# A change to a kernel

A Trainium2 kernel in raw Bass. Each change is traced through the code before it is run; then its result is given, and at the end why.

## The reference

~~~python
import numpy as np
import jax
import jax.numpy as jnp
def _softmax(x, axis=-1):
    return jax.nn.softmax(x, axis=axis)
def _gelu(x):
    return jax.nn.gelu(x, approximate=True)
def _silu(x):
    return jax.nn.silu(x)
def _sigmoid(x):
    return jax.nn.sigmoid(x)
def _layernorm(x, axis=-1, eps=1e-05):
    m = jnp.mean(x, axis=axis, keepdims=True)
    v = jnp.var(x, axis=axis, keepdims=True)
    return (x - m) / jnp.sqrt(v + eps)
def _scatter_add(tgt, idx, src, axis=0):
    return tgt.at[idx].add(src)
def _segment_sum(src, seg, n):
    return jax.ops.segment_sum(src, seg, n)
kernel_name = 'mk_conv_attn_hybrid_d2_conv_nchw256_r2_53d833'
def setup_inputs(seed: int=0):
    np.random.seed(seed)
    _w = jnp.asarray
    def _rec_inputs():
        import jax
        import jax.numpy as jnp
        _gk = jax.random.key(seed)
        x = -0.0002928 + 1 * jax.random.normal(jax.random.fold_in(_gk, 1), (4, 128, 32, 32), jnp.float32)
        return x
    x = _rec_inputs()
    def _L0_conv_setup():
        import jax, jax.numpy as jnp
        import numpy as np
        N, C, H, W = (4, 128, 32, 32)
        C_EMBED = C // 2
        key = jax.random.key(seed)
        k1, k2, k3, k4 = jax.random.split(key, 4)
        x = jax.random.normal(k1, (N, C, H, W), dtype=jnp.float32)
        theta_w = jax.random.normal(k2, (C_EMBED, C), dtype=jnp.float32) * 0.01
        phi_w = jax.random.normal(k3, (C_EMBED, C), dtype=jnp.float32) * 0.01
        proj_w = jax.random.normal(k4, (C, C), dtype=jnp.float32) * 0.01
        return {'x': x, 'theta_w': theta_w, 'phi_w': phi_w, 'proj_w': proj_w}
    _L0_conv_all = _L0_conv_setup()
    _L0_conv_in = {k: v for k, v in _L0_conv_all.items() if k in ('theta_w', 'phi_w', 'proj_w')}
    del _L0_conv_all
    def _L1_attn_setup():
        import jax, jax.numpy as jnp
        import numpy as np
        D = 128
        key = jax.random.key(seed)
        ks = jax.random.split(key, 7)
        B, N = (4, 2048)
        s = 1.0 / np.sqrt(D)
        return {'x': jax.random.normal(ks[0], (B, N, D), dtype=jnp.float32), 'Wk': jax.random.normal(ks[1], (D, D), dtype=jnp.float32) * s, 'bk': jax.random.normal(ks[2], (D,), dtype=jnp.float32) * 0.01, 'Wq': jax.random.normal(ks[3], (D, D), dtype=jnp.float32) * s, 'bq': jax.random.normal(ks[4], (D,), dtype=jnp.float32) * 0.01, 'Wv': jax.random.normal(ks[5], (D, D), dtype=jnp.float32) * s, 'bv': jax.random.normal(ks[6], (D,), dtype=jnp.float32) * 0.01}
    _L1_attn_all = _L1_attn_setup()
    _L1_attn_in = {k: v for k, v in _L1_attn_all.items() if k in ('Wk', 'bk', 'Wq', 'bq', 'Wv', 'bv')}
    del _L1_attn_all
    def _L1_ffn_setup():
        import jax, jax.numpy as jnp
        import numpy as np
        TOP_K = 2
        key = jax.random.key(seed)
        ks = jax.random.split(key, 4)
        B, L, D, H, E = (8, 2048, 128, 512, 8)
        s = 0.02
        return {'x': jax.random.normal(ks[0], (B, L, D), jnp.float32), 'Wg': jax.random.normal(ks[1], (D, E), jnp.float32) * s, 'bg': jnp.zeros((E,), jnp.float32), 'W1': jax.random.normal(ks[2], (E, D, H), jnp.float32) * s, 'b1': jnp.zeros((E, H), jnp.float32), 'W2': jax.random.normal(ks[3], (E, H, D), jnp.float32) * s, 'b2': jnp.zeros((E, D), jnp.float32)}
    _L1_ffn_all = _L1_ffn_setup()
    _L1_ffn_in = {k: v for k, v in _L1_ffn_all.items() if k in ('Wg', 'bg', 'W1', 'b1', 'W2', 'b2')}
    del _L1_ffn_all
    return {'x': x, 'L0_conv_theta_w': _L0_conv_in['theta_w'], 'L0_conv_phi_w': _L0_conv_in['phi_w'], 'L0_conv_proj_w': _L0_conv_in['proj_w'], 'L1_attn_Wk': _L1_attn_in['Wk'], 'L1_attn_bk': _L1_attn_in['bk'], 'L1_attn_Wq': _L1_attn_in['Wq'], 'L1_attn_bq': _L1_attn_in['bq'], 'L1_attn_Wv': _L1_attn_in['Wv'], 'L1_attn_bv': _L1_attn_in['bv'], 'L1_ffn_Wg': _L1_ffn_in['Wg'], 'L1_ffn_bg': _L1_ffn_in['bg'], 'L1_ffn_W1': _L1_ffn_in['W1'], 'L1_ffn_b1': _L1_ffn_in['b1'], 'L1_ffn_W2': _L1_ffn_in['W2'], 'L1_ffn_b2': _L1_ffn_in['b2']}
def reference(x, L0_conv_theta_w, L0_conv_phi_w, L0_conv_proj_w, L1_attn_Wk, L1_attn_bk, L1_attn_Wq, L1_attn_bq, L1_attn_Wv, L1_attn_bv, L1_ffn_Wg, L1_ffn_bg, L1_ffn_W1, L1_ffn_b1, L1_ffn_W2, L1_ffn_b2):
    import jax
    import jax.numpy as jnp
    def _L0_conv_ref(x, theta_w, phi_w, proj_w):
        import jax, jax.numpy as jnp
        import numpy as np
        N, C, H, W = (4, 128, 32, 32)
        C_EMBED = C // 2
        n, c, h, w = x.shape
        s = h * w
        xf = x.reshape(n, c, s)
        theta = jnp.einsum('ec,ncs->nse', theta_w, xf)
        phi = jnp.einsum('ec,ncs->nes', phi_w, xf)
        scale = jnp.sqrt(jnp.float32(theta_w.shape[0]))
        f = jnp.einsum('nse,net->nst', theta, phi) / scale
        f = jax.nn.softmax(f, axis=-1)
        y = jnp.einsum('nst,nct->ncs', f, xf)
        res = jnp.einsum('oc,ncs->nos', proj_w, y)
        return x + res.reshape(n, c, h, w)
    def _L1_attn_ref(x, Wk, bk, Wq, bq, Wv, bv):
        import jax, jax.numpy as jnp
        import numpy as np
        D = 128
        keys = jnp.einsum('bnd,de->bne', x, Wk) + bk
        queries = jnp.einsum('bnd,de->bne', x, Wq) + bq
        values = jnp.einsum('bnd,de->bne', x, Wv) + bv
        scale = 1.0 / jnp.sqrt(jnp.float32(D))
        scores = jnp.einsum('bqd,bkd->bqk', queries, keys) * scale
        attn = jax.nn.softmax(scores, axis=-1)
        out = jnp.einsum('bqk,bkd->bqd', attn, values)
        return out
    def _L1_ffn_ref(x, Wg, bg, W1, b1, W2, b2):
        import jax, jax.numpy as jnp
        import numpy as np
        TOP_K = 2
        B, L, D = x.shape
        E = W1.shape[0]
        xf = x.reshape(-1, D)
        gate_logits = xf @ Wg + bg
        top_w, top_i = jax.lax.top_k(gate_logits, TOP_K)
        top_w = jax.nn.softmax(top_w, axis=-1)
        w_dense = jnp.sum(jax.nn.one_hot(top_i, E, dtype=xf.dtype) * top_w[..., None], axis=1)
        out = jnp.zeros_like(xf)
        for e in range(E):
            h = jax.nn.gelu(xf @ W1[e] + b1[e], approximate=False)
            out = out + w_dense[:, e:e + 1] * (h @ W2[e] + b2[e])
        return out.reshape(B, L, D)
    def _gn(v, G=32, eps=1e-05):
        B_, C_, H_, W_ = v.shape
        g = v.reshape(B_, G, C_ // G, H_, W_)
        m = jnp.mean(g, axis=(2, 3, 4), keepdims=True)
        s = jnp.var(g, axis=(2, 3, 4), keepdims=True)
        return ((g - m) / jnp.sqrt(s + eps)).reshape(v.shape)
    def _ln_c(v, eps=1e-06):
        m = jnp.mean(v, axis=1, keepdims=True)
        s = jnp.var(v, axis=1, keepdims=True)
        return (v - m) / jnp.sqrt(s + eps)
    def _ln_t(v, eps=1e-05):
        m = jnp.mean(v, axis=-1, keepdims=True)
        s = jnp.var(v, axis=-1, keepdims=True)
        return (v - m) / jnp.sqrt(s + eps)
    def _to_tokens(v):
        B_, C_, H_, W_ = v.shape
        return v.reshape(B_, C_, H_ * W_).transpose(0, 2, 1)
    def _from_tokens(t, like):
        B_, C_, H_, W_ = like.shape
        return t.transpose(0, 2, 1).reshape(B_, C_, H_, W_)
    x = _L0_conv_ref(x, L0_conv_theta_w, L0_conv_phi_w, L0_conv_proj_w)
    t = _to_tokens(x)
    t = t + _L1_attn_ref(_ln_t(t), L1_attn_Wk, L1_attn_bk, L1_attn_Wq, L1_attn_bq, L1_attn_Wv, L1_attn_bv)
    t = t + _L1_ffn_ref(_ln_t(t), L1_ffn_Wg, L1_ffn_bg, L1_ffn_W1, L1_ffn_b1, L1_ffn_W2, L1_ffn_b2)
    x = _from_tokens(t, x)
    return x
_drawn_inputs = setup_inputs
def setup_inputs(seed=0):
    import zlib
    import numpy as np
    out = dict(_drawn_inputs(seed))
    spreads = {'L1_ffn_bg': (0.0, 0.1), 'L1_ffn_b1': (0.0, 0.458), 'L1_ffn_b2': (0.0, 0.1)}
    factors = {'L0_conv_theta_w': 8.0,
     'L0_conv_phi_w': 8.0,
     'L0_conv_proj_w': 8.0,
     'L1_attn_bk': 64.0,
     'L1_attn_bq': 34.342,
     'L1_attn_bv': 4.368}
    for name, (base, spread) in spreads.items():
        noise = np.random.default_rng([zlib.crc32(name.encode()), seed]).standard_normal(out[name].shape)
        drawn = base * np.exp(spread * noise) if base else spread * noise
        out[name] = jnp.asarray(drawn.astype(out[name].dtype))
    for name, factor in factors.items():
        out[name] = (out[name] * factor).astype(out[name].dtype)
    return out
~~~

## The kernel

This version passes the check below. Parts that the changes do not touch are left out, as marked.

~~~python
import math
from contextlib import ExitStack
import concourse.bass as bass
from concourse import mybir
F32 = mybir.dt.float32
F16 = mybir.dt.float16
BF16 = mybir.dt.bfloat16
I32 = mybir.dt.int32
U32 = mybir.dt.uint32
ALU = mybir.AluOpType
ACT = mybir.ActivationFunctionType
AX = mybir.AxisListType
P = 128
B = 4
S = 1024
T = S // P
TT = B * T
PAIRS = T // 2
UNITS = 2 * B
# ... lines 20 to 22 left out
WS = 64.0
HALF = 512
VW = P + 1
# ... lines 26 to 28 left out
E = 8
HID = 512
HC = HID // P
TR = 2 * P
CAP = TT * P + TR
CT = CAP // TR
MT = TT * P // TR
FIRST = 8
SECOND = 8
# ... lines 38 to 44 stand in the diff
def build(nc, x, theta_w, phi_w, proj_w, Wk, bk, Wq, bq, Wv, bv, Wg, bg, W1, b1, W2, b2, out):
    ds = bass.ds
    with ExitStack() as ctx:
        def sb(name, shape, dt):
            return ctx.enter_context(nc.sbuf_tensor(name, shape, dt))
# ... lines 50 to 53 left out
        X = sb("X", [P, B, S], F32)
        X16 = sb("X16", [P, 2, S], F16)
        X16h, X16l = (X16[:, j] for j in range(2))
# ... lines 57 to 62 stand in the diff
        VL = sb("VL", [P, 4, T, P], F16)
        EH = sb("EH", [P, 2, T, S], F16)
        EL = sb("EL", [P, 2, T, S], F16)
        E32 = sb("E32", [P, 2, S], F32)
        mx = sb("mx", [P, T], F32)
        mx16 = sb("mx16", [P, 2, PAIRS], F16)
        ident16 = sb("ident16", [P, P], F16)
        ident32 = sb("ident32", [P, P], F32)
        ones16 = sb("ones16", [P, P], F16)
        B2 = sb("B2", [P, P], F16)
# ... lines 73 to 110 left out
        mine = sb("mine", [P, 2, E, T], F32)
        posf = sb("posf", [P, 2, T], F32)
        posi = sb("posi", [P, 2, B * T], U32)
        gap = sb("gap", [P, B, T], F32)
# ... lines 115 to 122 stand in the diff
        E32h = [E32[:, h].rearrange("p (t n) -> p t n", t=2) for h in range(2)]
        tile_ends = sb("tile_ends", [P, MT], F32)
# ... lines 125 to 138 left out
        tabf = sb("tabf", [P, 2, FIRST + SECOND + REST], F32)
# ... lines 140 to 149 left out
        tin = EH0[:, 0:IN_BUFS * 2 * ROW].rearrange("p (b q r) -> p b q r", q=2, r=ROW)
        zT = EH0[:, IN_BUFS * 2 * ROW:IN_BUFS * 2 * ROW + 4 * TR].rearrange("p (b h r) -> p b h r", b=2, h=2)
        hh, hl = (EH1[:, at:at + 2 * HC * TR].rearrange("p (b r) -> p b r", b=2)
                  for at in (4 * TR, 4 * TR + 2 * HC * TR))
        y32 = [t.bitcast(F32)[:, TR * b:TR * (b + 1)].rearrange("p (q c) -> p q c", q=2)
               for t in (EL0, QK0[:, 8 * S:]) for b in range(t.shape[1] // (2 * TR))]
        yid = sb("yid", [P, Y_BUFS, 2], U32)
        VL0 = VL[:].rearrange("p a t c -> p (a t c)")
        half = EL1.shape[1] // 2
        yin = [t.bitcast(F32).rearrange("p (t s c) -> p t s c", t=T, s=2)
               for t in (EL1[:, 0:half], EL1[:, half:], VL0, EH0[:, half:])]
        zbuf = nc.dram_tensor("zbuf", [E * CAP + E * TR, ROW], F16, kind="Internal").ap()
        ybuf = nc.dram_tensor("ybuf", [2 * TT * P + PADS * TR, P], F32, kind="Internal").ap()
        SC = ps("SC", [P, 2, HALF])
        MX = ps("MX", [P, S])
        PV = ps("PV", [P, 2, HALF])
        PR = ps("PR", [P, 2, HALF])
        GR = PV[:, 1, 0:3 * P]
        WIDE = [t[:].rearrange("p b n -> p (b n)") for t in (SC, PV)]
# ... lines 169 to 211 left out
        iotas = sem("iotas")
# ... lines 213 to 219 left out
        gap_ready = sem("gap_ready")
        egap_ready = sem("egap_ready")
        rows_ready = sem("rows_ready")
        scattered = [sem(f"scattered{c}") for c in range(B)]
# ... lines 224 to 230 left out
        pad_done = sem("pad_done")
        pad_static = sem("pad_static")
# ... lines 233 to 241 left out
        y_ready = sem("y_ready")
# ... lines 243 to 248 left out
        y_in = [sem(f"y_in{k}") for k in range(2 * B + 2)]
        mixed = sem("mixed")
        summed = sem("summed")
# ... lines 252 to 317 left out
        def _(sp):
# ... lines 319 to 321 left out
            for b in range(B):
                sp.dma_start(X[:, b, :], x[b]).then_inc(x_in[b], 16)
# ... lines 324 to 334 left out
                sp.dma_start(W10b[e // PAIRS][:, e % PAIRS * HID:(e % PAIRS + 1) * HID],
                             W1[e, 0, :].partition_broadcast(P)).then_inc(w1_in, 16)
            sp.wait_ge(iotas, 7)
            unused = zbuf[E * CAP:, :].rearrange("(n q p) r -> n p q r", q=2, p=P)
            for n in range(E):
                sp.dma_start(unused[n, :, :, 0:2 * P], zer[:]).then_inc(pad_static, 16)
                sp.dma_start(unused[n, :, :, 2 * P:ROW], padid[:, E + n].bitcast(F16)).then_inc(pad_static, 16)
            for r in (0, 32):
                sp.dma_start(B232[r:r + E, :], b2).then_inc(b2_in, 16)
            def row(m, h):
                sp.wait_ge(mx_scaled, 2 * m + h + 1)
                for t in range(PAIRS):
                    c = h * HALF + t * P
                    sp.dma_start(QL[0:1, slot(m), c:c + P], mx16[:, h, t:t + 1]).then_inc(row_in[h], 16)
            for m in range(UNITS):
                if m == UNITS - 1:
                    sp.wait_ge(wexp_lo, PAIRS)
                    sp.dma_start(Xw.rearrange("p (e c d) -> p e c d", e=E, c=HC),
                                 W2.rearrange("e (c h) d -> h e c d", c=HC)).then_inc(wexp_in, 16)
# ... lines 354 to 361 left out
                    sp.dma_start(Xw[0:1], b1).then_inc(w1_in, 16)
            def pad(e):
                r = sp.value_load(padrow[0:1, e:e + 1], min_val=e * CAP, max_val=e * CAP + TT * P)
                rows_ = zbuf[ds(r, TR), :].rearrange("(q p) r -> p q r", q=2)
                sp.dma_start(rows_[:, :, 0:2 * P], zer[:]).then_inc(pad_done, 16)
                sp.dma_start(rows_[:, :, 2 * P:ROW], padid[:, e].bitcast(F16)).then_inc(pad_done, 16)
            def load_tile(j):
                b = j % IN_BUFS
                if j >= IN_BUFS:
                    sp.wait_ge(y_ready, j - IN_BUFS + 1)
                r = sp.value_load(tabi[0:1, 0, j:j + 1], min_val=0, max_val=(E * CAP + E * TR) // TR - 1)
                sp.dma_start(tin[:, b], zbuf[ds(r * TR, TR), :].rearrange("(q p) r -> p q r", q=2)) \
                    .then_inc(tin_full[b], 16)
            H = T // 2
            def load_outputs(k, first, n):
                y_rows = ybuf[2 * P * first:2 * P * (first + n), :].rearrange("(t p s) c -> p t s c", p=P, s=2)
                t = first % T
                sp.dma_start(yin[first // T][:, t:t + n], y_rows).then_inc(y_in[k], 16)
            def store(k):
                sp.wait_ge(o_ready, k + 1)
                c = slice(k % 2 * HALF, (k % 2 + 1) * HALF)
                sp.dma_start(out[k // 2][:, c], X[:, k // 2, c]).then_inc(out_done, 16)
            def written(tiles_):
# ... lines 385 to 388 left out
            sp.wait_ge(pad_static, 16 * 2 * E)
            sp.wait_ge(table_ready, 2)
            for c in range(2):
                sp.wait_ge(scattered[c], 16 * 2 * T)
# ... lines 393 to 395 left out
            sp.wait_ge(scattered[2], 16 * 2 * T)
# ... lines 397 to 400 left out
            sp.wait_ge(pad_done, 16 * 2 * E)
            sp.wait_ge(table_ready, 6)
            sp.wait_ge(scattered[3], 16 * 2 * T)
# ... lines 404 to 415 left out
        def _(pool):
# ... lines 417 to 423 left out
            iot(ZN[:, :, 0], [[2 * P, TT]], base=0, channel_multiplier=2).then_inc(iotas, 1)
# ... lines 425 to 430 stand in the diff
            iot(tile_ends[:], [[TR, MT]], base=0, **kw).then_inc(iotas, 1)
            iot(iotaj[:], [[1, REST]], base=0, **kw).then_inc(iotas, 1)
            iot(ecap[:], [[CAP, E]], base=0, **kw).then_inc(iotas, 1)
            iot(ecapt[:], [[CT, E]], base=0, **kw).then_inc(iotas, 1)
# ... lines 435 to 443 stand in the diff
            nc.gpsimd.memset(QK[0:CE, :, 1, :], 0.0).then_inc(preset, 1)
# ... lines 445 to 447 left out
            nc.gpsimd.memset(ZZ[:, :, 0:1], CST).then_inc(preset, 1)
            nc.gpsimd.memset(ZZ[:, :, P:P + 1], 0.0).then_inc(preset, 1)
            nc.gpsimd.memset(pick[:], 0.0).then_inc(pick_zero, 1)
            pool.wait_ge(pick_zero, 1)
            for r in (0, 32):
                k = slice(r, r + E)
# ... lines 454 to 456 left out
            def scatter(first, n):
                for k in range(first, first + n):
                    t, q = divmod(k, 2)
                    nc.gpsimd.indirect_dma_start(
                        out=zbuf, out_offset=bass.IndirectOffsetOnAxis(ap=posi[:, q, t:t + 1], axis=0),
                        in_=ZZ[:, t, :], in_offset=None).then_inc(scattered[t // T], 16)
            IN_UNIT = 4
            for s in STEPS:
                u, a, _, _ = roles(s)
                before = pair_before(s)
                if s >= UNITS or (u is None and a is None and before is None):
                    continue
                def normalise(a_, i):
                    n = i + (PAIRS * a_ + 1)
                    t = ds(i * 2 + T * (a_ % B), 2)
                    k = ds(i * 2, 2)
                    def wide(r, first=0):
# ... lines 474 to 480 left out
                    nc.gpsimd.tensor_tensor(Z[:, :, 1:P], ZC[:, :, 1:P], wide(rstd[:, a_ % 2, k], 1), ALU.mult).then_inc(zh_ready, 1)
# ... lines 482 to 557 left out
        def _(pe):
            def mm(o, w, r, start, stop):
                return nc.tensor.matmul(o, w, r, start=start, stop=stop)
# ... lines 561 to 564 left out
            for s in STEPS:
                u, a, m, v = roles(s)
                n_mx = mx_pairs(s)
                def residual_stream():
                    pe.wait_ge(x_in[v], 16)
                    pe.wait_ge(mx_free, n_mx)
                    for t in range(T):
                        last = nc.tensor.transpose(MX[:, t * P:(t + 1) * P], X[:, v, t * P:(t + 1) * P], ident32[:])
# ... lines 573 to 576 left out
                def transposes(i):
                    bank, _ = product(v, "rows")
                    o_ = rows_product()
                    pe.wait_ge(pr_free[bank], used(v, "rows", i) + 1)
                    pe.wait_ge(z_split, i + (PAIRS * (v - B) + 2))
                    for h in range(2):
                        for q in range(2):
                            t = i * 2 + (T * (v % B) + q)
                            at = h * 256 + q * P
                            last = mm(o_[:, at:at + P], ZZ[:, ds(t, 1), h * P:(h + 1) * P], ident16[:], True, True)
# ... lines 587 to 589 left out
                def values(i):
# ... lines 591 to 595 left out
                    for q in range(2):
                        c = i * 256 + q * P
                        o_ = o[:, q * P:(q + 1) * P]
                        mm(o_, xh[:, ds(c, P)], W16[:, lay, 2, 0, :], True, False)
                        mm(o_, xh[:, ds(c, P)], W16[:, lay, 2, 1, :], False, False)
                        last = mm(o_, xl[:, ds(c, P)], W16[:, lay, 2, 0, :], False, True)
                    last.then_inc(pr_full[bank], 1)
                def projected(name, i):
                    bank, o_ = product(v, name)
# ... lines 605 to 609 left out
                    last = mm(o_, W16[:, lay, j, 1, :], xh[:, ds(i * 256, 256)], False, True)
                    last.then_inc(pr_full[bank], 1)
                def maxima(i, p):
                    pe.wait_ge(mx_free, i * 2 + (n_mx + p + 1))
                    for h in range(2):
                        last = mm(MX[:, h * HALF:(h + 1) * HALF], QH[:, slot(m), ds(i * 256 + p * P, P)],
# ... lines 616 to 648 left out
                def logits(i):
# ... lines 650 to 654 left out
                    for t in range(2 * i, 2 * i + 2):
                        last = router(o_[:, t * E:(t + 1) * E], slice(t * P, (t + 1) * P))
# ... lines 657 to 667 left out
                def rows_whole():
                    for h in range(2):
# ... lines 670 to 673 left out
                        for t in range(h * PAIRS, (h + 1) * PAIRS):
                            if t % 2 == 0:
                                pe.wait_ge(z_split, t // 2 + (PAIRS * (v - B) + 2))
                            for k in range(2):
                                at = k * HALF + t % PAIRS * P
                                last = nc.tensor.transpose(rows_half(h)[:, at:at + P],
                                                           ZZ[:, T * (v % B) + t, k * P:(k + 1) * P], ident16[:])
                        last.then_inc(mx_full, 1)
                def logits_whole():
                    if s > UNITS:
                        full, o_ = last_logits, MX[:, 0:T * E]
                    else:
                        bank, o_ = product(v, "logits")
# ... lines 687 to 689 left out
                    for h in range(2):
                        pe.wait_ge(mx_free, n_mx + h + 2)
                        for t in range(h * PAIRS, (h + 1) * PAIRS):
                            last = router(o_[:, t * E:(t + 1) * E], slice(t * P, (t + 1) * P))
# ... lines 694 to 698 left out
                routed = v is not None and v >= UNITS and not whole(v)
# ... lines 700 to 774 left out
                if s == 0:
                    pe.wait_ge(aug_copied, 1)
                    mm(GR[:, 2 * P:3 * P], WT32[:, 0, :], WT32[:, 1, :], True, True).then_inc(gram_full, 1)
                with pe.Fori(2, PAIRS) as i:
                    pair(i, False, rest=True)
            FT = [PR[:, h, :].bitcast(F16) for h in range(2)]
            def rows_T(j, b, n):
# ... lines 782 to 784 left out
                for h in range(2):
                    for q in range(2):
                        at = h * TR + q * P
                        last = nc.tensor.transpose(FT[b % 2][:, at:at + P], tin[:, b, q, h * P:(h + 1) * P], ident16[:])
                last.then_inc(zt_full, 1)
            def hidden(j, b, first):
# ... lines 791 to 794 left out
                for c in range(HC):
                    o_ = WIDE[b % 2][:, c * TR:(c + 1) * TR]
                    w = ds(e * HID + c * P, P)
                    mm(o_, W1H[:, w], zT[:, b % 2, 0, :], True, False)
                    mm(o_, W1H[:, w], zT[:, b % 2, 1, :], False, False)
                    last = mm(o_, W1L[:, w], zT[:, b % 2, 0, :], False, True)
                last.then_inc(h_full, 1)
            def output(j, b, first, carried_over=False):
                pe.wait_ge(hl_ready, j + 1)
                if not first:
                    pe.wait_ge(y_ready, j - 1)
                e = expert(pe, last_experts if carried_over else tile_expert, b % 2 if carried_over else b)
# ... lines 807 to 822 stand in the diff
            last_experts = expert_registers(pe, "pe_last_expert", 2)
            load_experts(pe, tile_expert, 0)
# ... lines 825 to 872 left out
            for b in range(B):
                if b == 0:
                    pe.wait_ge(y_ready, NT)
                for t in range(T):
                    if b >= 2 and t % PAIRS == 0:
                        pe.wait_ge(o_ready, 2 * b - 3 + t // PAIRS)
                    pe.wait_ge(summed, T * b + t + 1)
                    last = nc.tensor.transpose(WIDE[b % 2][:, t * P:(t + 1) * P], TOK[:, T * b + t, :], ident32[:])
                    if t % PAIRS == PAIRS - 1:
                        last.then_inc(o_full, 1)
        @block.scalar
        def _(act):
# ... lines 885 to 904 left out
            FT = [PR[:, h, 0:TR].bitcast(F16) for h in range(2)]
# ... lines 906 to 908 left out
            for s in STEPS:
                u, a, m, v = roles(s)
                n_mx = mx_pairs(s)
                def high_x():
# ... lines 913 to 916 left out
                    cp(X16h[:], X[:, v, :]).then_inc(x_hi, 1)
                def residual_stream():
                    act.wait_ge(mx_full, n_mx)
                    cp(TOK[:, T * v:T * v + T, :], MX[:]).then_inc(mx_free, 1)
# ... lines 921 to 932 left out
                def values(i):
                    bank, product_ = product(v, "values")
                    act.wait_ge(pr_full[bank], used(v, "values", i) + 1)
                    cp(VH[:, v % 4, ds(i * 2, 2), 0:P], product_, 1 / WS).then_inc(pr_high[bank], 1)
                def projected(name, i):
# ... lines 938 to 940 left out
                    if name == "queries":
                        cp(QH[:, slot(v), c], product_, 1 / WS).then_inc(pr_high[bank], 1)
                    else:
                        cp(KH[0:CE, slot(v), c], product_[0:CE, :], 1 / WS)
                        cp(KL[CE:P, slot(v), c], product_[CE:P, :], 1 / WS).then_inc(pr_high[bank], 1)
                def exponentials(x, i, p, h):
# ... lines 947 to 955 left out
                    nc.scalar.activation(E32h[h][:, p, :], SC[:, p, :], ACT.Exp, scale=sc)
                    nc.scalar.activation(EH[:, x % 2, ds(i * 2 + p, 1), c], SC[:, p, :], ACT.Exp, scale=sc) \
                        .then_inc(sc_free, 1)
                def rstds(a_, i):
                    k = i + (PAIRS * a_ + 1)
                    act.wait_ge(mv_ready, 2 * i + (T * a_ + 2))
                    nc.scalar.activation(lnv[:], mv[:, a_ % 2, ds(i * 2, 2), 1], ACT.Ln, bias=lnc[:, 0:1]) \
                        .then_inc(ln_ready, 1)
# ... lines 964 to 969 stand in the diff
                        exponentials(u, i, 0, 0)
                    if first and v is not None and v < B:
# ... lines 972 to 975 left out
                    if routed and i < 2:
# ... lines 977 to 982 stand in the diff
                        exponentials(*late, 0, 1)
                    if routed and i == 0:
# ... lines 985 to 989 left out
                    if routed and i == 0:
# ... lines 991 to 998 left out
                def normalise(a_, i):
# ... lines 1000 to 1002 left out
                    for q in range(2):
                        k = 2 * i + q
                        t = T * (a_ % B) + k
                        for o_ in ((Z, ZC)[n % 2][:, q, 1:P], ZZ[:, t, 1:P]):
                            last = nc.scalar.activation(o_, TOK[:, t, 1:P], ACT.Identity,
                                                        scale=rstd[:, a_ % 2, k:k + 1], bias=nmr[:, a_ % 2, k:k + 1])
                    last.then_inc(z_ready, 1)
# ... lines 1010 to 1014 left out
                def second_weights(i):
                    act.wait_ge(wexp_in, 16)
                    g = slice(i * T, (i + 1) * T)
                    cp(W2HL[:, g, 0, :], Xg[:, g, :], WS).then_inc(wexp_scaled, 1)
# ... lines 1019 to 1034 left out
                if s == UNITS:
# ... lines 1036 to 1040 left out
                    turned()
                    rstds(a, 0)
# ... lines 1043 to 1048 stand in the diff
                if s == UNITS + 1:
                    rstds(*before)
# ... lines 1051 to 1063 left out
            def gelu(j):
                b = j % 2
                act.wait_ge(h_full, j + 1)
                nc.scalar.activation(WIDE[b], WIDE[b], ACT.Gelu, scale=1 / WS).then_inc(h_ready, 1)
# ... lines 1068 to 1070 left out
                cp(hh[:, b, :], WIDE[b]).then_inc(hh_ready, 1)
            for j in range(NT):
                gelu(j)
                if j + 2 < NT:
# ... lines 1075 to 1081 stand in the diff
                cp(X[:, k // 2, c], WIDE[k // 2 % 2][:, c]).then_inc(o_ready, 1)
        @block.vector
        def _(dve):
            nc.vector.memset(nvec[:], -1.0)
            nc.vector.memset(svec[:, 0:1], 1.0)
            nc.vector.memset(svec[:, 1:2], WS).then_inc(vecs, 1)
            nc.vector.memset(ones16[:], 1.0).then_inc(const_ready, 1)
            nc.vector.memset(B2[:], 0.0).then_inc(b2_zeroed, 1)
# ... lines 1090 to 1092 left out
            nc.vector.memset(svec[0:1, 1:2], WS / CST).then_inc(vecs, 1)
# ... lines 1094 to 1112 left out
            nc.vector.scalar_tensor_tensor(out=W16[:, 0, 2, 1, :], in0=SC[:, 0, P:2 * P], scalar=WS,
                                           in1=W16[:, 0, 2, 0, :], op0=ALU.mult, op1=ALU.subtract).then_inc(w_ready, 1)
            def augment():
# ... lines 1116 to 1120 left out
                nc.vector.scalar_tensor_tensor(out=Wg32[:], in0=Wg0b[:], scalar=nvec[:, 0:1], in1=Wg32[:],
                                               op0=ALU.mult, op1=ALU.add).then_inc(vecs, 1)
# ... lines 1123 to 1126 left out
            def later_weights():
                dve.wait_ge(w_hi, 3)
                for o, i_ in ((W16[:, 1, 0, :, :], GR[:, 2 * P:3 * P]), (W16[:, 1, 2, :, :], W32[:, 4, :])):
                    nc.vector.scalar_tensor_tensor(out=o[:, 1, :], in0=i_, scalar=WS, in1=o[:, 0, :], op0=ALU.mult,
                                                   op1=ALU.subtract).then_inc(w_ready, 1)
                nc.vector.scalar_tensor_tensor(out=WG16[:, 1, :], in0=Wg32[:], scalar=WS, in1=WG16[:, 0, :],
                                               op0=ALU.mult, op1=ALU.subtract).then_inc(w_ready, 1)
                dve.wait_ge(b2_high, 2)
                r = slice(32, 32 + E)
# ... lines 1136 to 1142 stand in the diff
                links += 1
                instruction.then_inc(chain, 1)
                dve.wait_ge(chain, links)
            def tops(c):
# ... lines 1147 to 1149 left out
                link(nc.vector.memset(spare[:], 0.0))
                for t in range(T):
                    nc.vector.max_index(topi[:, t, :], top[:, t, :], lg[:, t, :])
                nc.vector.tensor_tensor(gap[:, c, :], top[:, :, 1], top[:, :, 0], ALU.subtract).then_inc(gap_ready, 1)
                link(nc.vector.memset(spare[:], 0.0))
                link(nc.vector.tensor_copy(topf[:], topi[:, :, 0:2].rearrange("p t s -> p s t")))
            def picks(c):
                nc.vector.tensor_copy(ZN[:, T * c:T * c + T, 1], topf[:, 0, :])
                for q in range(2):
                    last = nc.vector.tensor_tensor(hot[:, q], iota_e[:],
# ... lines 1160 to 1170 stand in the diff
                sums_ = rank_sums(c)
                dve.wait_ge(rank_full, c + 1)
                link(nc.vector.tensor_tensor_scan(flat(befo), sums_[:, E * T - 1:2 * E * T - 1], flat(restart), 0.0,
                                                  ALU.add, ALU.mult))
                link(nc.vector.tensor_tensor(rank_base[:], befo[:], start[:].unsqueeze(2).to_broadcast([P, E, T]),
                                             ALU.add))
                nc.vector.tensor_tensor(flat(rows), sums_[:, 0:E * T], flat(rank_base), ALU.add)
                last = nc.vector.tensor_tensor(start[:], rank_base[:, :, T - 1],
                                               sums_[:, E * T:].rearrange("p (e t) -> p e t", e=E)[:, :, T - 1], ALU.add)
                last.then_inc(rank_read, 1)
                dve.wait_ge(rank_read, c + 1)
                for q in range(2):
                    last = nc.vector.tensor_tensor(mine[:, q], hot[:, q], rows[:], ALU.mult)
                link(last)
                for q in range(2):
                    last = nc.vector.reduce_sum(posf[:, q, :], mine[:, q].rearrange("p e t -> p t e"), AX.X)
# ... lines 1187 to 1194 left out
            def table(at, n, segs):
# ... lines 1196 to 1207 left out
                nc.vector.scalar_tensor_tensor(out=tabi[:, 0, j0], in0=tabf[:, 0, j0], scalar=bases[:, 0:1],
                                               in1=iotaj[:, 0:n], op0=ALU.add, op1=ALU.add).then_inc(table_ready, 1)
# ... lines 1210 to 1228 left out
            for s in STEPS:
# ... lines 1230 to 1281 left out
                def sums(i, p):
# ... lines 1283 to 1296 left out
                def newton_square(a_, i):
                    dve.wait_ge(r0_ready, i + (PAIRS * a_ + 1))
                    nc.vector.tensor_tensor(nt[:], r0[:], r0[:], ALU.mult).then_inc(newton, 1)
                def newton_slope(a_, i):
                    dve.wait_ge(newton, i * 3 + (3 * PAIRS * a_ + 1))
                    nc.vector.scalar_tensor_tensor(out=nt2[:], in0=mv[:, a_ % 2, 2 * i:2 * i + 2, 1], scalar=EPS,
                                                   in1=nt[:], op0=ALU.add, op1=ALU.mult).then_inc(newton, 1)
# ... lines 1304 to 1320 left out
                def logits_whole():
# ... lines 1322 to 1327 left out
                    nc.vector.tensor_scalar(LG[:, v % 2], product_.rearrange("p (t e) -> p t e", e=E), 1 / WS, None,
                                            ALU.mult).then_inc(read, 1)
# ... lines 1330 to 1338 left out
                routed = v is not None and v >= UNITS and not whole(v)
                def pair(i, before):
# ... lines 1341 to 1347 left out
                    if on_a:
                        sums(i, 0)
# ... lines 1350 to 1352 left out
                        residual(i, 0)
                    if u == UNITS - 1 and i > 0:
# ... lines 1355 to 1360 stand in the diff
                    if on_a:
                        written(i, 0)
# ... lines 1363 to 1414 left out
                if s == UNITS:
# ... lines 1416 to 1422 left out
                    logits_whole()
# ... lines 1424 to 1429 stand in the diff
                if s == UNITS + 1:
# ... lines 1431 to 1441 left out
            def low_halves(j):
# ... lines 1443 to 1446 left out
                nc.vector.tensor_tensor(hl[:, b, :], WIDE[b], hh[:, b, :], ALU.subtract).then_inc(hl_ready, 1)
            def output(j):
                b = j % Y_BUFS
                if j >= Y_BUFS:
                    dve.wait_ge(y_out[b], 32 * (j // Y_BUFS))
# ... lines 1452 to 1478 stand in the diff
            logits_whole()
            tops(B - 1)
            picks(B - 1)
            for j in range(NT):
# ... lines 1483 to 1492 left out
                if j == 6:
# ... lines 1494 to 1502 stand in the diff
_SHAPES = {"x": (B, P, S), "L1_attn_bk": (1, P), "L1_attn_bq": (1, P), "L1_attn_bv": (1, P),
# ... lines 1504 to 1519 left out
~~~

## The check

Each version is built for the chip and then run in the instruction-level simulator with its race detector on. The run must end, and the outputs must be finite and agree with the reference within bounds. A version can fail by a data race, a semaphore race, a deadlock, NaN or inf, wrong values, a read of memory that it has not written, or a refusal by the build. The simulator fills memory that was never written with NaN and refuses most reads of bytes that still belong to an earlier tile.

## Change 1, to the kernel above

~~~diff
--- before.py
+++ after.py
@@ -38,7 +38,7 @@
 REST = TT * P * 2 // TR + E - FIRST - SECOND
 NT = TT * P * 2 // TR + E - 1
 EARLY = (B - 1) * S * 2 // TR + E - 1
-ROW = 2 * P + 4
+ROW = 2 * P + 8
 PADS = E + E
 IN_BUFS = 8
 Y_BUFS = 24
@@ -57,6 +57,7 @@
         TOK = sb("TOK", [P, TT, P], F32)
         ZZ = sb("ZZ", [P, TT, ROW], F16)
         ZN = ZZ[:, :, 2 * P:ROW].bitcast(I32)
+        ZW = ZN[:, :, 2:4].bitcast(F32)
         QK = sb("QK", [P, 3, 4, S], F16)
         QH, QL, KH, KL = (QK[:, :, j, :] for j in range(4))
         VH = sb("VH", [P, 4, T, VW], F16)
@@ -115,8 +116,9 @@
         egap = sb("egap", [P, B * T], F32)
         den = sb("den", [P, B * T], F32)
         spare = sb("spare", [P, 1], F32)
-        WT = sb("WT", [P, 2, TT], F32)
-        padid = sb("padid", [P, PADS, 2, 2], I32)
+        WT = sb("WT", [P, 2, T], F32)
+        share = sb("share", [P, 2, 2], F32)
+        padid = sb("padid", [P, PADS, 2, 4], I32)
         zer = sb("zer", [P, 2, 2 * P], F16)
         EH0, EH1 = (EH[:, j].rearrange("p a b -> p (a b)") for j in range(2))
         EL0, EL1 = (EL[:, j].rearrange("p a b -> p (a b)") for j in range(2))
@@ -425,6 +427,7 @@
             nc.gpsimd.memset(padid[:, :, :, 1], 2 * E).then_inc(iotas, 1)
             iot(padid[:, :, :, 0], [[TR, PADS], [P, 2]], base=2 * TT * P - 1, channel_multiplier=1) \
                 .then_inc(iotas, 1)
+            nc.gpsimd.memset(padid[:, :, :, 2:4], 0).then_inc(iotas, 1)
             nc.gpsimd.memset(zer[:], 0.0).then_inc(iotas, 1)
             kw = dict(channel_multiplier=0, allow_small_or_imprecise_dtypes=True)
             iot(iota_e[:], [[1, E], [0, T]], base=0, **kw).then_inc(iotas, 1)
@@ -435,9 +438,10 @@
             iot(start[:], [[CAP, E]], base=0, **kw).then_inc(iotas, 1)
             nc.gpsimd.memset(restart[:], 1.0).then_inc(iotas, 1)
             nc.gpsimd.memset(ones16f[:], 1.0).then_inc(iotas, 1)
+            nc.gpsimd.memset(ZW[:, (B - 1) * T:], 1.0).then_inc(iotas, 1)
             nc.gpsimd.memset(tri[:], 1.0).then_inc(tri_zero, 1)
             pool.wait_ge(tri_zero, 1)
-            pool.wait_ge(iotas, 12)
+            pool.wait_ge(iotas, 14)
             nc.gpsimd.affine_select(out=tri[:], in_=tri[:], compare_op=ALU.is_gt, fill=0.0, base=0,
                                     pattern=[[1, P]], channel_multiplier=-1).then_inc(iotas, 1)
             nc.gpsimd.memset(restart[:, :, 0:1], 0.0).then_inc(iotas, 1)
@@ -807,16 +811,14 @@
                 both = [W2HL[:, ds(e * HC + c, 1), :, :] for c in range(HC)]
                 mine = pick[:, ds(e, 1), :]
                 for q in range(2):
-                    o_ = MX[:, (b % 2) * HALF + q * TR:(b % 2) * HALF + (q + 1) * TR]
+                    o_ = MX[:, (b % 2) * HALF + q * P:(b % 2) * HALF + (q + 1) * P]
                     for c in range(HC):
                         k = slice(c * TR + q * P, c * TR + (q + 1) * P)
-                        if c < HC - 1:
-                            mm(o_, hh[:, b % 2, k], both[c], c == 0, False)
-                            mm(o_[:, 0:P], hl[:, b % 2, k], both[c][:, :, 0, :], False, False)
-                        else:
-                            mm(o_[:, 0:P], hl[:, b % 2, k], both[c][:, :, 0, :], False, False)
-                            mm(o_[:, 0:P], mine, B2[:], False, False)
-                            last = mm(o_, hh[:, b % 2, k], both[c], False, True)
+                        mm(o_, hh[:, b % 2, k], both[c][:, :, 0, :], c == 0, False)
+                        mm(o_, hl[:, b % 2, k], both[c][:, :, 0, :], False, False)
+                        if c == HC - 1:
+                            mm(o_, mine, B2[:], False, False)
+                        last = mm(o_, hh[:, b % 2, k], both[c][:, :, 1, :], False, c == HC - 1)
                 last.then_inc(y_full, 1)
             pe.wait_ge(table_ready, 2)
             tile_expert = expert_registers(pe, "pe_expert", IN_BUFS)
@@ -964,6 +966,9 @@
                     act.wait_ge(ln_ready, k)
                     nc.scalar.activation(r0[:], lnv[:], ACT.Exp, bias=lnc[:, 1:2], scale=-0.5).then_inc(r0_ready, 1)
                 routed = v is not None and v >= UNITS and not whole(v)
+                def gaps(c):
+                    act.wait_ge(gap_ready, c + 1)
+                    nc.scalar.activation(egap[:, T * c:T * c + T], gap[:, c, :], ACT.Exp).then_inc(egap_ready, 1)
                 def pair(i, before, first=False):
                     late = late_pair(u, a, i)
                     if u is not None:
@@ -977,6 +982,8 @@
                         transposed(3 * i)
                     if u is not None:
                         exponentials(u, i, 1, 0)
+                    if routed and i == 2:
+                        gaps(v - UNITS)
                     if before is not None:
                         rstds(*before)
                     if late is not None:
@@ -1043,6 +1050,7 @@
                     normalise(a, 0)
                     rstds(a, 1)
                     normalise(a, 1)
+                    gaps(2)
                     rstds(a, 2)
                     normalise(a, 2)
                     continue
@@ -1075,7 +1083,7 @@
                     rows_T(j + 2)
             nc.scalar.preload_act_table_set("natural_log_exp_and_others")
             act.wait_ge(gap_ready, B)
-            nc.scalar.activation(egap[:], gap[:].rearrange("p c t -> p (c t)"), ACT.Exp).then_inc(egap_ready, 1)
+            nc.scalar.activation(egap[:, (B - 1) * T:], gap[:, B - 1, :], ACT.Exp).then_inc(egap_ready, 1)
             for k in range(2 * B):
                 act.wait_ge(o_full, k + 1)
                 c = slice(k % 2 * HALF, (k % 2 + 1) * HALF)
@@ -1136,7 +1144,7 @@
                 nc.vector.scalar_tensor_tensor(out=B2[r, :], in0=B232[r, :], scalar=WS, in1=B2[r, :], op0=ALU.mult,
                                                op1=ALU.subtract).then_inc(b2_ready, 1)
             dve.wait_ge(const_ready, 2)
-            dve.wait_ge(iotas, 14)
+            dve.wait_ge(iotas, 16)
             links = 0
             def link(instruction):
                 nonlocal links
@@ -1160,11 +1168,13 @@
                                                    topf[:, q:q + 1, :].to_broadcast([P, E, T]), ALU.is_equal)
                 link(last)
                 nc.vector.tensor_tensor(picked[:], hot[:, 0], hot[:, 1], ALU.add).then_inc(picked_ready, 1)
-            def weigh():
-                dve.wait_ge(egap_ready, 1)
-                link(nc.vector.tensor_scalar(den[:], egap[:], 1.0, WS, ALU.add, ALU.mult))
-                link(nc.vector.reciprocal(WT[:, 0, :], den[:]))
-                link(nc.vector.tensor_tensor(WT[:, 1, :], egap[:], WT[:, 0, :], ALU.mult))
+            def weigh(c):
+                dve.wait_ge(egap_ready, c + 1)
+                t = slice(T * c, T * c + T)
+                first, second = (ZW[:, t, q] if c < B - 1 else WT[:, q, :] for q in range(2))
+                link(nc.vector.tensor_scalar(den[:, t], egap[:, t], 1.0, WS, ALU.add, ALU.mult))
+                link(nc.vector.reciprocal(first, den[:, t]))
+                link(nc.vector.tensor_tensor(second, egap[:, t], first, ALU.mult))
             def place(c):
                 def flat(t):
                     return t[:].rearrange("p e t -> p (e t)")
@@ -1355,6 +1365,7 @@
                         shift(*before)
                         e_low_late(u, i - 1)
                     if routed and i == 2:
+                        weigh(v - UNITS)
                         place(v - UNITS)
                     if on_m:
                         maxima(i, 1)
@@ -1424,6 +1435,7 @@
                     tops(2)
                     picks(2)
                     last_unit_pair(2)
+                    weigh(2)
                     place(2)
                     last_unit_pair(3)
                     continue
@@ -1452,27 +1464,34 @@
                 words = tin[:, j % IN_BUFS, :, 2 * P:ROW].bitcast(I32)
                 nc.vector.scalar_tensor_tensor(out=yid[:, b, :], in0=words[:, :, 1], scalar=tabf[:, 1, j:j + 1],
                                                in1=words[:, :, 0], op0=ALU.not_equal, op1=ALU.add)
+                parts = words[:, :, 2:4].bitcast(F32)
+                link(nc.vector.scalar_tensor_tensor(out=share[:, j % 2, :], in0=words[:, :, 1],
+                                                    scalar=tabf[:, 1, j:j + 1], in1=parts[:, :, 0], op0=ALU.is_equal,
+                                                    op1=ALU.mult))
+                link(nc.vector.tensor_tensor(share[:, j % 2, :], share[:, j % 2, :], parts[:, :, 1], ALU.max))
                 dve.wait_ge(y_full, j + 1)
-                sums = MX[:, (j % 2) * HALF:(j % 2 + 1) * HALF].rearrange("p (q k d) -> p q d k", q=2, k=2)
-                nc.vector.reduce_sum(y32[b], sums, AX.X).then_inc(y_ready, 1)
-            def mix(n):
-                t, half = divmod(n, 2)
-                if half == 0:
-                    if t < (B - 1) * T and t % PAIRS == 0:
-                        dve.wait_ge(y_in[t // PAIRS], 16)
-                    if t >= (B - 1) * T and t % 2 == 0:
-                        dve.wait_ge(y_in[2 * (B - 1) + t % T // 2], 16)
-                    src, w = yin[t // T][:, t % T, 0, :], WT[:, 0, t:t + 1]
-                else:
-                    src, w = yin[t // T][:, t % T, 1, :], WT[:, 1, t:t + 1]
-                    dve.wait_ge(mixed, t + 1)
-                nc.vector.scalar_tensor_tensor(out=TOK[:, t, :], in0=src, scalar=w, in1=TOK[:, t, :], op0=ALU.mult,
-                                               op1=ALU.add).then_inc(summed if half else mixed, 1)
-            def mixes(ns):
-                tiles_ = sorted(set(n // 2 for n in ns))
+                for q in range(2):
+                    at = (j % 2) * HALF + q * P
+                    last = nc.vector.tensor_scalar(y32[b][:, q, :], MX[:, at:at + P], share[:, j % 2, q:q + 1], None,
+                                                   ALU.mult)
+                last.then_inc(y_ready, 1)
+            def add_halves(k):
+                t = slice(k * PAIRS, (k + 1) * PAIRS)
+                at = slice(k % 2 * PAIRS, (k % 2 + 1) * PAIRS)
+                dve.wait_ge(y_in[k], 16)
+                link(nc.vector.tensor_tensor(TOK[:, t, :], TOK[:, t, :], yin[k // 2][:, at, 0, :], ALU.add))
+                link(nc.vector.tensor_tensor(TOK[:, t, :], TOK[:, t, :], yin[k // 2][:, at, 1, :], ALU.add))
+                nc.vector.memset(spare[:], 0.0).then_inc(summed, PAIRS)
+            def mix(k):
+                dve.wait_ge(y_in[2 * (B - 1) + k], 16)
                 for half in range(2):
-                    for t in tiles_:
-                        mix(2 * t + half)
+                    for i in (2 * k, 2 * k + 1):
+                        t = (B - 1) * T + i
+                        if half:
+                            dve.wait_ge(mixed, i + 1)
+                        nc.vector.scalar_tensor_tensor(out=TOK[:, t, :], in0=yin[B - 1][:, i, half, :],
+                                                       scalar=WT[:, half, i:i + 1], in1=TOK[:, t, :], op0=ALU.mult,
+                                                       op1=ALU.add).then_inc(summed if half else mixed, 1)
             second_weights(1)
             counted_tiles(takes[:], ALU.is_ge, TR)
             counted_tiles(touched[:], ALU.is_gt, 0)
@@ -1494,9 +1513,11 @@
                     table(FIRST + SECOND, REST, 2 * E)
             for j in (NT - 2, NT - 1):
                 output(j)
-            weigh()
-            for k in range(T * B // 2):
-                mixes(range(4 * k, 4 * k + 4))
+            for k in range(2 * (B - 1)):
+                add_halves(k)
+            weigh(B - 1)
+            for k in range(T // 2):
+                mix(k)
 _INS = ["x", "L0_conv_theta_w", "L0_conv_phi_w", "L0_conv_proj_w", "L1_attn_Wk", "L1_attn_bk", "L1_attn_Wq",
         "L1_attn_bq", "L1_attn_Wv", "L1_attn_bv", "L1_ffn_Wg", "L1_ffn_bg", "L1_ffn_W1", "L1_ffn_b1", "L1_ffn_W2",
         "L1_ffn_b2"]
~~~

### Trace

**Step 1. Inventory, in diff order.**
- `ROW` goes 260 to 264 f16. This resizes `ZZ`, `zbuf`, `tin` and the start of `zT`.
- `ZW` is a new F32 view of words 2 and 3 of each `ZZ` tail.
- `WT` shrinks to `[P,2,T]`, `share` `[P,2,2]` is new, and `padid` gets four words.
- Pool: a memset of `padid[...,2:4]`, a memset of `ZW` for chunk 3, and a wait going 12 to 14.
- PE `output`: the high and low products now accumulate in one 128-column slice of `MX`.
- ACT: `gaps(c)` is called at routed pair 2, in the `s == UNITS` block, and (inlined) at the end.
- DVE: `iotas` 14 to 16, `weigh(c)` per chunk, `share` in `output`, `add_halves` and a new `mix`.

**Step 2. Shapes and layout.** The tail is 264-256 = 8 f16 = 4 words. `padid[:, e].bitcast(F16)` is `[P,2,8]`, which matches `2 * P:ROW`. A row is 528 bytes and the tail starts at byte 512, so every word is 4-byte aligned. `tin` takes 8*2*264 = 4224 elements of `EH0` and `zT` ends at 5248, inside 8192. `yin[3]` starts at 4096; the old `tin` also reached past it (4160). That view holds chunk 3's outputs, which depend on the last expert tiles; the lines gating its load are left out. Growth is 256 (`ZZ`) + 256 (`padid`) + 16 (`share`) - 192 (`WT`) = 336 bytes per partition. The total cannot be formed from the printed lines.

**Step 3. `iotas` counts.** Old order: `ZN` 1, padid word 1 2, padid word 0 3, `zer` 4, `iota_e` 5, `tile_ends` 6, `iotaj` 7, `ecap` 8, `ecapt` 9, `start` 10, `restart` 11, `ones16f` 12. That agrees with 12. The new order puts padid words 2:4 at 4, `zer` at 5, `tile_ends` at 7, and the `ZW` memset at 14. `pool.wait_ge(iotas, 14)` covers it. `affine_select` makes 15 and the `restart` column memset 16, so DVE's 16 is exact. Does SP's unchanged `sp.wait_ge(iotas, 7)` still cover `padid` and `zer`? They are increments 2 to 5, so yes.

**Step 4. Who writes the tail before the scatter reads `ZZ[:, t, :]`?** Word 0 comes from the iota and word 1 from `picks`. Words 2 and 3 for chunks 0 to 2 come from `weigh(c)`, and for chunk 3 from the Pool memset, which Pool itself waited for before any scatter. In `weigh(c)` all three instructions go through `link`, which waits on `chain`, and `place(c)` follows, producing the `posi` that the scatter needs as its offsets. The Pool wait before `scatter` is left out, but it must follow `place(c)` for the offsets to be valid, and the weights land earlier on the same engine. No NaN bytes remain in a row: `padid` words 2:4 are zero for pad rows.

**Step 5. Values of `share`.** First choice (word 1 equals the tile's expert): 1 * part0, then max with part1. Part0 = 1/(WS(1+e)) and part1 = e*part0 with e = exp(second-first) <= 1, so the max is part0. Second choice: 0, then max with part1 = part1 > 0. Pad: 2E never matches and both parts are 0, giving 0. Chunk 3: both parts are 1.0, so share is 1, and `WT` applies the weight in `mix`. The 1/WS is applied once in each path.

The I32 and F32 inputs are mixed in one instruction; the Trainium skill's VectorE page says integers are converted to FP32 internally, and small ids are exact. Each instruction takes at most one PSUM input: `tensor_scalar` reads `MX` and a `[P,1]` SBUF scalar.

**Step 6. Ordering in `output`.** Both `share` writes are linked, so the scalar reads are not the stale same-engine read that the VectorE page warns about. `share[:, j % 2]` is rewritten two tiles later, after intervening chain waits. `tin` words are read before `y_ready`, which releases the buffer to SP. `y_ready` sits on the second `tensor_scalar`; DVE is FIFO, so the first is done too.

**Step 7. PSUM groups.** For q = 0: hh*hi with start at c = 0, hl*hi, hh*lo, then at c = 3 the bias before the closing hh*lo. All name columns q*128 to q*128+127 of bank `b % 2`. For q = 1, start clears the bank's bits, but q = 0's group is closed and its data stay, as the PSUM page states. PE's `pe.wait_ge(y_ready, j - 1)` keeps the bank from being rewritten under DVE's reads: tile 2 waits for 1, meaning tile 0 has been read. The operand `both[c][:, :, 1, :]` has the shape of the `0` form that the old code used. The sum hi+lo is the same as the old reduce.

**Step 8. `egap_ready` and `gap_ready`.** Chunks 0, 1 (routed), 2 and 3 each increment once, in ACT order; the waits are c+1. Can `weigh(2)` deadlock? DVE runs `tops(2)`, `picks(2)`, `last_unit_pair(2)`, `weigh(2)`. ACT runs `normalise(a, 1)`, `gaps(2)`, `rstds(a, 2)`. `gaps(2)` needs only `tops(2)`, which precedes any DVE wait for the third rstds. That closes.

For routed pair 2, ACT reaches `gaps` after `exponentials(u, 2, 1, 0)`. DVE waits in `weigh` after `e_low_late(u, i - 1)`. A cycle would need that exponential to depend on DVE work printed after `weigh`, such as `maxima(i, 1)`, by way of PE order. The lines that would show this are left out, and none printed makes the cycle. `tops` must precede `place` in any case.

**Step 9. The tail.** `add_halves(k)`, k = 0: `y_in[0]`, tiles 0:4, `yin[0]` rows 0:4; k = 3: tiles 12:16, `yin[1]` rows 4:8; k = 5: tiles 20:24, `yin[2]` rows 4:8. Both adds are linked, then the memset raises `summed` by 4. After six trips it is 24. `mix(0..3)` waits `y_in[6..9]`, the same indices as the old formula. `mixed` now counts only chunk 3: i+1 runs 1 to 8, and both half-0 increments of a pair precede their waits. `summed` reaches 32, and PE's largest wait is 32. PE's wait of 1 to 4 simply opens at 4.

Is `then_inc(summed, PAIRS)` legal on a compute instruction? The skill's overview lists compute semaphores as stepping by 1, while no printed builder line shows a refusal of 4. This stays a small open risk.

**Step 10. ACT tables.** `gaps` uses Exp beside the Ln and Exp of `rstds`; the final one follows the preload of `natural_log_exp_and_others`. Chunk 3's `egap` slice is written before `weigh(B - 1)`, which waits for 4.

**Step 11. Weighing.** No fault is established. The riskiest new access is the scatter reading `ZW` words that DVE wrote; it is closed by the linked `reciprocal` and `tensor_tensor` ahead of `place(c)`. The residual doubts are the unseen interleaving at routed pair 2, the increment by 4, and the 336 bytes. The forecast is a pass.

Verdict before the run: it passes the check (chance of passing: 78 in 100).

### Result

The version produced NaN or inf.

~~~text
NonfiniteError: ZZ has 7 nan elements, 0.02071496212121212%
~~~

## Trying a fix

The message counts 7 NaN in a read of `ZZ`; 7 over 0.0207% is 33792 = 128 × 264 elements, exactly one `ZZ[:, t, :]` as `scatter` reads it, in F16. Nothing there need be unwritten: `ZW` puts arbitrary F32 weights into the tail. Their low halves, read as F16, have an all-ones exponent about once in 32; 256 words give about 8, close to 7. `ZW = ZN[:, :, 2:4].bitcast(F32)` with the writes of `weigh(c)` sets this off. `load_tile` would carry the same patterns into `tin`. The repair must carry the weights as valid F16 values without losing their precision. A high and a low F16 half per weight fill the same four elements, cure both copies at the source and keep every count and size.

~~~diff
--- before.py
+++ after.py
@@ -58,5 +58,5 @@
         ZZ = sb("ZZ", [P, TT, ROW], F16)
         ZN = ZZ[:, :, 2 * P:ROW].bitcast(I32)
-        ZW = ZN[:, :, 2:4].bitcast(F32)
+        ZW = ZZ[:, :, 2 * P + 4:ROW]
         QK = sb("QK", [P, 3, 4, S], F16)
         QH, QL, KH, KL = (QK[:, :, j, :] for j in range(4))
@@ -439,5 +439,5 @@
             nc.gpsimd.memset(restart[:], 1.0).then_inc(iotas, 1)
             nc.gpsimd.memset(ones16f[:], 1.0).then_inc(iotas, 1)
-            nc.gpsimd.memset(ZW[:, (B - 1) * T:], 1.0).then_inc(iotas, 1)
+            nc.gpsimd.memset(ZW[:, (B - 1) * T:], 0.5).then_inc(iotas, 1)
             nc.gpsimd.memset(tri[:], 1.0).then_inc(tri_zero, 1)
             pool.wait_ge(tri_zero, 1)
@@ -1172,8 +1172,12 @@
                 dve.wait_ge(egap_ready, c + 1)
                 t = slice(T * c, T * c + T)
-                first, second = (ZW[:, t, q] if c < B - 1 else WT[:, q, :] for q in range(2))
+                first, second = (WT[:, q, :] for q in range(2))
                 link(nc.vector.tensor_scalar(den[:, t], egap[:, t], 1.0, WS, ALU.add, ALU.mult))
                 link(nc.vector.reciprocal(first, den[:, t]))
                 link(nc.vector.tensor_tensor(second, egap[:, t], first, ALU.mult))
+                if c < B - 1:
+                    both = WT[:].rearrange("p q t -> p t q")
+                    link(nc.vector.tensor_copy(ZW[:, t, 0:2], both))
+                    link(nc.vector.tensor_tensor(ZW[:, t, 2:4], both, ZW[:, t, 0:2], ALU.subtract))
             def place(c):
                 def flat(t):
@@ -1465,5 +1469,7 @@
                 nc.vector.scalar_tensor_tensor(out=yid[:, b, :], in0=words[:, :, 1], scalar=tabf[:, 1, j:j + 1],
                                                in1=words[:, :, 0], op0=ALU.not_equal, op1=ALU.add)
-                parts = words[:, :, 2:4].bitcast(F32)
+                halves = tin[:, j % IN_BUFS, :, 2 * P + 4:ROW]
+                parts = den[:, 0:4].rearrange("p (q s) -> p q s", s=2)
+                link(nc.vector.tensor_tensor(parts, halves[:, :, 0:2], halves[:, :, 2:4], ALU.add))
                 link(nc.vector.scalar_tensor_tensor(out=share[:, j % 2, :], in0=words[:, :, 1],
                                                     scalar=tabf[:, 1, j:j + 1], in1=parts[:, :, 0], op0=ALU.is_equal,
~~~

Every tail element is now a finite F16, so both copies read clean values. High plus low keeps an absolute error near 2^-25 against weights near 2^-7; chunk 3 gets 0.5 + 0.5 = 1. `den` columns 0 to 3 are free once `weigh(0)` is done, and all its new accesses are linked, so no space or `iotas` count changes. Left are the strided `WT` view and later faults in the tail that the first one hid. Chance of passing: 83 in 100.

The patched version passed the check.

The run confirms that finite F16 halves in the tail clear the fault; the patched version was not run on a chip. This cures it at the source for both the scatter and the reload. "The repair must carry the weights as valid F16 values" is too strong: moving the unchanged bytes under an integer type should also keep them from being read as F16. Given up are exact F32 shares, plus one more linked DVE instruction per expert tile and two per early chunk.

## Why change 1 failed

The rule that decides is that a DMA's operand is judged finite in the dtype of the view through which it is read, whatever its bytes mean to later readers; it is inferred from the message, whose count fits the scatter's read of `ZZ`, and from the check. Before the change the tail held only small integers, which spell finite halves. On a chip (not run) no harm is expected: the Trainium skill's DMA page makes ordinary copies plain memory copies, and the printed compute reads the weights only as F32.

The trace in hindsight. Step 4 asked the right question, who fills words 2 and 3 before the scatter, but closed it with "No NaN bytes remain in a row". It checked that the bytes were written and never what they spell in the dtype of the reading operand. Step 2 likewise checked only alignment and widths. The stated check lists NaN or inf among its failures, without limiting it to the outputs. Step 11 then named this very access as the riskiest and closed it by ordering alone.

Step 9's open doubt about `then_inc(summed, PAIRS)` was no fault in the check: the patched version keeps it and passed. The counts of steps 2, 3 and 9 hold on recounting.

To carry over. When a change packs F32 words into an F16 tile that a DMA moves under its F16 type, test what each 16-bit half spells in F16: small non-negative integers stay finite, while the low mantissa half of a computed float is NaN or inf about once in 32.
